# A change to a kernel

A Trainium2 kernel in raw Bass. Each change is traced through the code before it is run; then its result is given, and at the end why.

## The inputs

From the reference program:

~~~python
kernel_name = 'mk_decoder_postln_d1_seqx_r8_d3d1ed'
~~~

The reference program's inputs, by name, type and shape:

~~~text
x: float32 [64, 64, 256]
ctx_2048: float32 [64, 64, 256]
L0_attn_qkv_w: float32 [768, 256]
L0_attn_qkv_b: float32 [768]
L0_attn_out_w: float32 [256, 256]
L0_attn_out_b: float32 [256]
L0_attn_alibi_slopes: float32 [16]
L0_xattn_Wh: float32 [2, 128, 128]
L0_xattn_wg_w: float32 [256, 256]
L0_xattn_wo_w: float32 [256, 256]
L0_xattn_gn_gamma: float32 [256]
L0_xattn_gn_beta: float32 [256]
L0_ffn_gate_w: float32 [64, 256]
L0_ffn_experts_w1: float32 [64, 176, 256]
L0_ffn_experts_w2: float32 [64, 256, 176]
L0_ffn_shared_gate_up: float32 [704, 256]
L0_ffn_shared_down: float32 [256, 352]
~~~

## The kernel

This version passes the check below. Parts that the changes do not touch are left out, as marked.

~~~python
from contextlib import ExitStack
import math
import numpy as np
import concourse.bass as bass
from concourse import mybir
F32 = mybir.dt.float32
BF16 = mybir.dt.bfloat16
I32 = mybir.dt.int32
U32 = mybir.dt.uint32
ACT = mybir.ActivationFunctionType
ALU = mybir.AluOpType
AX = mybir.AxisListType.X
P = 128
B, S, D = 64, 64, 256
T = B * S
NT = T // P
H, HD = 16, 16
VD = HD + 1
RH = 2
E, I, K = 64, 176, 6
IC = I // 2
SH = 2 * I
SC = 3
# ... lines 24 to 36 left out
RANKED = 16
BACKS = 6
ALONE = 1
SHELVED = ("wqkv", "wout", "wht", "wh", "wg", "wo", "sgu")
# ... lines 41 to 47 stand in the diff
W1 = 2 * (IM + IQ)
UW = W1 + 2 * D
QUAD_CREDIT = {"ux_evac": 4, "silu_done": 5, "y_evac": 6}
CREDIT = 6
def decoder_layer(nc, a, out):
    listd = nc.dram_tensor("expert_rows", ((BLOCKS + 1) * P, ROW), F32, kind="Internal").ap()
    yd = nc.dram_tensor("expert_results", (T * K, D), F32, kind="Internal").ap()
    with ExitStack() as ctx:
# ... lines 56 to 58 left out
        def sem(name):
            if name not in sems:
                sems[name] = ctx.enter_context(nc.semaphore(name))
            return sems[name]
        def ev(name, t):
            n = PER_TILE.get(name, 1)
            return sem(name), (t + 1 + CREDIT) * n
        def paged(step, t):
            return sem("page_steps"), (t + CREDIT) * len(PAGE) + PAGE.index(step) + 1
        def clipped(name, t):
            return ev(name, min(t, NT - 1) if isinstance(t, int) else t)
        def half(name, t, h):
            return sem(name), (t + CREDIT) * 2 + h + 1
        def credit(eng, *names):
            for name in names:
                eng.sem_inc(sem(name), QUAD_CREDIT.get(name, CREDIT) * PER_TILE.get(name, 1))
        def drain(lags, ways, since, until=None):
            deep = -(-max(l for l, _ in lags) // ways) * ways
            for s in range(NT + since, NT + (deep if until is None else until)):
                for l, f in lags:
                    if 0 <= s - l < NT:
                        f((s - l) // ways, (s - l) % ways)
        def tiles(eng, lags, ways=2, until=None, ahead=0, since=0):
            deep = max(ahead, -(-max(l for l, _ in lags) // ways) * ways)
            for s in range(since, deep):
                for l, f in lags:
                    if s - l >= 0:
                        f((s - l) // ways, (s - l) % ways)
            with eng.Fori(0, (NT - deep) // ways) as i:
                for r in range(ways):
                    for l, f in lags:
                        f(i + (deep + r - l) // ways, (r - l) % ways)
            drain(lags, ways, 0, until)
# ... lines 92 to 96 left out
        def product(step):
            return sem("table_products"), ("taken", "starts", "first", "page", "ranked", "order").index(step) + 1
        def table_step(step):
            return sem("table_steps"), ("pages", "own_b", "list", "first_page", "found").index(step) + 1
        def expert_of(group, v):
            return (group & (E - 1)) + ((group >> (4 + 2 * v)) & 3) if v else group & (E - 1)
        def quad(name, q):
            return sem(name), (q + 1 + QUAD_CREDIT[name]) * PER_TILE.get(name, 1)
        def page_evac(q, v):
            return sem("y_evac"), (q + QUAD_CREDIT["y_evac"]) * 4 + v + 1
# ... lines 107 to 110 left out
        def quads(eng, lags, looked_up=(), table=None, per=1, top=1 << 12, deep=4, looped=None, begin=None, last=None):
# ... lines 112 to 133 left out
            ahead = {}
# ... lines 135 to 221 left out
        bias = part([H, S])
# ... lines 223 to 262 left out
        pair_ve, pair_rt, pair_nm, pair_rs, pair_sh = ([sb(f"pair_{n}{u}", [P, 2]) for u in range(2)]
                                                       for n in ("ve", "rt", "nm", "rs", "sh"))
        fill, after, offset, need, jump, base, place, current = (
            sb(n, [P, E]) for n in ("fill", "after", "offset", "need", "jump", "base", "place", "current"))
# ... lines 267 to 270 left out
        ones_f = sb("ones_f", [P, E])
# ... lines 272 to 292 left out
        th = [p_flat[u][:, 0, 0:SC * P].rearrange("p (c n) -> p c n", c=SC) for u in range(2)]
        sg = [p_flat[u][:, 1, 0:SC * P].rearrange("p (c n) -> p c n", c=SC) for u in range(2)]
        sh = [pt[u][:, 0:SC, :] for u in range(2)]
# ... lines 296 to 341 left out
        ps_x2t, ps_g, ps_u = bank(5), bank(6, SC), bank(7, SC)
# ... lines 343 to 374 left out
        def at(stage, t, ways=2):
            stage(t // ways, t % ways)
        def two(stage):
            return lambda k, u: stage(2 * k + u // 2, u % 2)
# ... lines 379 to 390 left out
        def _(sp):
# ... lines 392 to 426 left out
            def when_free(e, slots, loaded, copied):
# ... lines 428 to 430 left out
                sp.wait_ge(sem(copied), done + 4 * CREDIT)
# ... lines 432 to 486 left out
            sp.wait_ge(sem("y_evac"), units * 8 + 4 * QUAD_CREDIT["y_evac"])
# ... lines 488 to 497 left out
        def _(pe):
# ... lines 499 to 533 left out
            def prob_transpose(h):
                def stage(k, u):
# ... lines 536 to 538 left out
                    pe.wait_ge(*half("pt_evac", t + h - 1, 1 - h))
# ... lines 540 to 543 left out
                    q.then_inc(sem("pt_ready"), 1)
                return stage
            def out_project(k, u):
                t = 2 * k + u
                pe.wait_ge(*ev("ot_evac", t))
                pe.wait_ge(*clipped("s_read", t + 2))
# ... lines 550 to 569 left out
            def out_transpose(k, u):
                t = 2 * k + u
                pe.wait_ge(*ev("o_norm", t))
                pe.wait_ge(*clipped("v_evac", t + 2))
# ... lines 574 to 576 left out
            def attend(k, u):
                t = 2 * k + u
                pe.wait_ge(*ev("pt_evac", t))
# ... lines 580 to 587 left out
            def b_transpose(k, u):
                t = 2 * k + u
                pe.wait_ge(*ev("ln1_done", t))
                pe.wait_ge(*clipped("s_read", t + 4))
# ... lines 592 to 604 left out
            def b_scores(k, u):
# ... lines 606 to 608 left out
                pe.wait_ge(*clipped("s_read", t + 6))
# ... lines 610 to 675 left out
            def c_z_gate(k, u):
                c_gate(k, u)
                c_z(k, u)
            def c_out(k, u):
                t = 2 * k + u
                pe.wait_ge(*ev("z_evac", t))
                pe.wait_ge(*ev("gn_done", t - 1))
# ... lines 683 to 685 left out
            def c_transpose(k, u):
                t = 2 * k + u
                pe.wait_ge(*ev("gn_done", t))
# ... lines 689 to 692 left out
            def c_project(k, u):
# ... lines 694 to 699 left out
            def x2_transpose(k, u):
                t = 4 * k + u
                pe.wait_ge(*ev("ln2_done", t))
                pe.wait_ge(*ev("x2t_evac", t - 1))
# ... lines 704 to 706 left out
            def router(k, u):
                t = 2 * k + u
                pe.wait_ge(*ev("x2t_evac", t))
# ... lines 710 to 713 left out
            def ranks(k, u):
                t = 2 * k + u
                pe.wait_ge(*ev("mask_done", t))
# ... lines 717 to 719 left out
            def shared_up(g):
                ps = (ps_g, ps_u)[g]
                def stage(k, u):
                    t = 2 * k + u
                    if g == 0:
                        pe.wait_ge(*ev("x2t_evac", t))
                        pe.wait_ge(*ev("sg_done", t - 1))
                    else:
                        pe.wait_ge(*ev("sh_done", t - 1))
# ... lines 729 to 733 left out
                    q.then_inc(sem("gu_ready"), 1)
                return stage
            def shared_down(k, u):
                t = 2 * k + u
                pe.wait_ge(*ev("sh_done", t))
                pe.wait_ge(*ev("xsh_done", t - 1))
                pe.wait_ge(*clipped("ln2_sum", t + 3))
                for m in range(SC):
                    q = pe.matmul(ps_sd, sh[u][:, m, :], sdn[:, m, :], start=m == 0, stop=m == SC - 1)
# ... lines 743 to 746 left out
            at(c_out, 0)
            at(c_z_gate, 1, 4)
            at(c_transpose, 0)
            at(c_out, 1)
            at(c_z_gate, 2, 4)
            at(c_project, 0)
            at(c_transpose, 1)
            at(c_out, 2)
            at(c_z_gate, 3, 4)
            at(c_project, 1)
            at(x2_transpose, 0, 4)
            at(c_transpose, 2)
            at(router, 0)
            at(c_out, 3)
            at(c_z_gate, 4, 4)
            at(ranks, 0)
            at(c_project, 2)
            at(x2_transpose, 1, 4)
            at(c_transpose, 3)
            at(router, 1)
# ... lines 767 to 773 stand in the diff
            pe.matmul(ps_taken, kept_pages[:], ident[:, 0:NT], start=True, stop=True).then_inc(sem("table_products"), 1)
            pe.wait_ge(*table_step("pages"))
            pe.matmul(ps_start, tri_f[0:E, 0:E], pages_of, start=True, stop=True)
            pe.matmul(ps_cum, pages_of, tri_f[0:E, 0:E + 1], start=True, stop=True).then_inc(sem("table_products"), 1)
            shared_up(0)((NT - 1) // 2, (NT - 1) % 2)
            pe.wait_ge(*table_step("own_b"))
            for h in range(2):
                pe.matmul(ps_exp[h * E:(h + 1) * E, :], ones_f[0:E, :], before_b, start=True, stop=True)
# ... lines 782 to 790 left out
            pe.matmul(ps_order, ones_f[0:ORD, :], found, start=True, stop=True).then_inc(sem("table_products"), 1)
# ... lines 792 to 803 left out
            def b_down_last(k, u):
                q = 2 * k + u
                pe.wait_ge(*quad("silu_done", q))
                pe.wait_ge(*quad("y_evac", q - 2))
                pe.wait_ge(*ev("w2_copied", q))
# ... lines 809 to 814 left out
                pe.wait_ge(*quad("y_evac", q - 1))
                for t in range(2, 6):
                    sum_front(t)
                pe.wait_ge(*quad("y_evac", q))
# ... lines 819 to 837 left out
            def b_down(k, u):
                q = 2 * k + u
                pe.wait_ge(*quad("silu_done", q))
                pe.wait_ge(*quad("y_evac", q - 1))
                pe.wait_ge(*ev("w2_copied", q))
# ... lines 843 to 847 left out
            def b_up(k, u):
                q = 2 * k + u
                pe.wait_ge(*quad("ux_evac", q))
                pe.wait_ge(*quad("silu_done", q - 1))
                pe.wait_ge(*ev("w1_copied", q))
# ... lines 853 to 861 left out
                m.then_inc(sem("h_ready"), 1)
# ... lines 863 to 866 left out
                m.then_inc(sem("h_ready"), 1)
# ... lines 868 to 885 left out
        @block.scalar
        def _(act):
            load_consts(act, "qkv_consts", qkv_consts[1:])
            load_consts(act, "bias_consts", bias_consts)
# ... lines 890 to 896 stand in the diff
            act.wait_ge(sem("vbd_zeroed"), 6)
            def load_xt(k, u):
                t = 2 * k + u
                if not isinstance(t, int) or t >= 2:
                    act.wait_ge(*ev("v_ready", t - 2))
                    load(act, xt[u][:], a["x_t"][:, bass.ds(t * P, P)].rearrange("(c p) n -> p c n", p=P), f"xt_ld{u}")
            def norm_apply(name, t, u, src, dst=None):
                act.wait_ge(*ev(name + "_rstd", t))
                _, _, _, _, rs, y = ln[name, u]
                act.activation(y[:] if dst is None else dst, src, ACT.Identity, bias=shift[name, u][1][:],
                               scale=rs[:]).then_inc(sem(name + "_done"), 1)
# ... lines 908 to 911 left out
            def q_evac(k, u):
# ... lines 913 to 915 left out
                for m in range(2):
                    q = act.activation(qt[u][:, m, :], ps_q[m], ACT.Identity, bias=bqs[:, m:m + 1], scale=float(HD) ** -0.5)
                q.then_inc(sem("q_evac"), 1)
            def exps(k, u):
                t = 2 * k + u
                act.wait_ge(*ev("centred", t))
                act.activation(prob[u][:], prob[u][:], ACT.Exp).then_inc(sem("exp_done"), 1)
            def pt_evac(h):
                def stage(k, u):
# ... lines 925 to 927 left out
                    act.wait_ge(*half("pt_ready", t, h))
                    act.activation(pt[u][:, 4 * h:4 * h + 4, :], ps_pt, ACT.Copy).then_inc(sem("pt_evac"), 1)
# ... lines 930 to 943 left out
            def ot_evac(k, u):
# ... lines 945 to 947 left out
                for c in range(2):
                    q = act.activation(ot[u][:, c, :], ps_ot[:, c, :], ACT.Identity, bias=bv[:, c:c + 1])
# ... lines 950 to 954 left out
            tiles(act, [(3, exps), (2, v_evac), (2, q_evac), (7, xbt_evac), (3, pt_evac(0)), (0, load_xt), (6, apply1),
                        (3, pt_evac(1)), (4, ot_evac)], until=1)
# ... lines 957 to 960 left out
            at(pt_evac(0), NT - 2)
            at(pt_evac(1), NT - 2)
# ... lines 963 to 966 left out
            at(pt_evac(0), NT - 1)
            at(ot_evac, NT - 2)
            at(pt_evac(1), NT - 1)
# ... lines 970 to 979 left out
            def z_evac(k, u):
                t = 2 * k + u
                act.wait_ge(*ev("zw_ready", t))
                act.wait_ge(*ev("co_ready", t - 2))
                act.activation(zt[u][:], ps_z, ACT.Copy).then_inc(sem("z_evac"), 1)
            def w_evac(k, u):
                t = 2 * k + u
# ... lines 987 to 999 stand in the diff
                act.wait_ge(*ev("pair_done", t))
                act.activation(ln["gn", u][5][:], ps_co, ACT.Identity, bias=pair_sh[u][:, 0:1],
                               scale=pair_rs[u][:, 0:1]).then_inc(sem("gn_done"), 1)
# ... lines 1003 to 1009 stand in the diff
                act.activation(row[u][:, D + K:D + 2 * K], slot(places, t), ACT.Copy)
                act.wait_ge(*ev("pair_done", t + 2))
                own = u % 2
                act.activation(row[u][:, 0:D], ln["ln2", u % 2][0][:], ACT.Identity, bias=pair_sh[own][:, 1:2],
                               scale=pair_rs[own][:, 1:2]).then_inc(sem("ln2_done"), 1)
            def scale_shift(k, u):
# ... lines 1016 to 1018 left out
                for c in range(2):
                    q = act.activation(yt[u][:, c, :], ps_ct[:, c, :], ACT.Identity, bias=beta[:, c:c + 1],
                                       scale=gamma[:, c:c + 1])
                q.then_inc(sem("yt_done"), 1)
            def x2t_evac(k, u):
                t = 2 * k + u
                act.wait_ge(*ev("x2t_ready", t))
                act.wait_ge(*ev("gu_ready", t - 2))
                act.activation(x2t[u][:], ps_x2t, ACT.Copy).then_inc(sem("x2t_evac"), 1)
            def lg_evac(k, u):
                t = 2 * k + u
                act.wait_ge(*ev("lg_ready", t))
                act.wait_ge(*ev("rest_done", t - 2))
                act.activation(lg[u][:, 0:E], ps_lg, ACT.Copy).then_inc(sem("lg_evac"), 1)
            def top6_negative(k, u):
# ... lines 1034 to 1036 left out
                act.activation(ntop[u][:], top[u][:, 0:1], ACT.Copy, scale=-1.0).then_inc(sem("ntop_done"), 1)
            def above_top(k, u):
                t = 4 * k + u
                act.wait_ge(*ev("ntop_done", t))
                act.activation(slot(above, t), top[u % 2][:, 0:K], ACT.Exp, bias=ntop[u % 2][:])
                act.activation(row[u][:, D + 2 * K:ROW], top[u % 2][:, 0:K], ACT.Exp, bias=ntop[u % 2][:])\
                   .then_inc(sem("above_done"), 1)
            def top6_float(k, u):
# ... lines 1045 to 1086 stand in the diff
            at(z_evac, 4)
# ... lines 1088 to 1099 stand in the diff
            act.wait_ge(sem("tables"), 1)
            def load_rows(k, u, *pages_of_two):
                q = 2 * k + u
                if isinstance(k, int) and q == 0:
# ... lines 1104 to 1106 left out
                act.wait_ge(*ev("uplace_done", q - 2))
# ... lines 1108 to 1112 left out
            def y_evac(k, u, ps=ps_y):
# ... lines 1114 to 1116 left out
                for v in range(4):
                    act.activation(uy[:, 4 * u + v, :], ps[v], ACT.Identity, scale=uweight[u][:, v:v + 1])\
                       .then_inc(sem("y_evac"), 1)
            def y_evac_last(k, u):
                y_evac(k, u, ps_last)
            def silu(k, u):
                q = 2 * k + u
                act.wait_ge(*ev("y_ready", q - 2))
                act.wait_ge(*half("h_ready", q, 0))
                act.activation(uhr[:, 2 * u:2 * u + 2, :], ps_hr.rearrange("p (b n) -> p b n", b=2), ACT.Silu)
                act.wait_ge(*half("h_ready", q, 1))
                act.activation(uhm[:, 4 * u:4 * u + 4, :], ps_hm.rearrange("p (b n) -> p b n", b=4), ACT.Silu)\
                   .then_inc(sem("silu_done"), 1)
            quads(act, [(5, y_evac), (0, load_rows), (3, silu)], (load_rows,), order, 2, 1 << 16, 6, page_rounds,
                  [(5, y_evac), (3, silu), (0, load_rows)], {y_evac: y_evac_last})
            def root3(k, u):
# ... lines 1133 to 1136 left out
                act.activation(ve[:], mv[:, 1:2], ACT.Sqrt, bias=eps[:, 0:1]).then_inc(sem("ln3_root"), 1)
# ... lines 1138 to 1144 left out
            act.preload_act_table(ACT.Sqrt)
            tiles(act, [(0, root3), (2, apply3), (2, store_e)], ways=4)
# ... lines 1147 to 1149 left out
        def _(pool):
# ... lines 1151 to 1159 left out
            def rstd(name, col, ways=2):
                def stage(k, u):
# ... lines 1162 to 1164 left out
                    pool.tensor_tensor(ve[:], mv[:, 1:2], eps[:, col:col + 1], ALU.add).then_inc(sem(name + "_var"), 1)
                    pool.wait_ge(*ev(name + "_var", t))
                    pool.wait_ge(*ev(name + "_done", t - ways))
                    pool.tensor_tensor(rs[:], ve[:], mhalf[:], ALU.pow)
                    nm, sh_ = shift[name, u]
                    pool.tensor_tensor(nm[:], mv[:, 0:1], minus[:], ALU.mult).then_inc(sem(name + "_pow"), 1)
                    pool.wait_ge(*ev(name + "_pow", t))
                    pool.tensor_tensor(sh_[:], nm[:], rs[:], ALU.mult).then_inc(sem(name + "_rstd"), 1)
                return stage
            def add_bias(k, u):
# ... lines 1175 to 1177 left out
                pool.tensor_tensor(xnb[u][:], xn[u][:], bout[:], ALU.add).then_inc(sem("xnb_done"), 1)
            tiles(pool, [(0, add_bias), (2, rstd("ln1", 0))])
# ... lines 1180 to 1202 left out
            for t in range(ALONE, NT):
                own = back[t % BACKS]
                pool.wait_ge(*back_landed(t))
                for j in (1, 2):
                    pool.tensor_tensor(own[:, 0, :], own[:, 0, :], own[:, j, :], ALU.add).then_inc(sem("back_added"), 1)
# ... lines 1208 to 1212 left out
        def _(dve):
# ... lines 1214 to 1220 left out
                for par in range(2):
                    own = vbd[u][par * S:(par + 1) * S].rearrange("p b (g a d) -> p b g a d", a=2, d=VD)
                    dve.memset(own[:, :, :, par, HD:VD], 1.0).then_inc(sem("vbd_zeroed"), 1)
            dve.memset(sdn[0:32, 2, :], 0.0).then_inc(sem("zeroed"), 1)
# ... lines 1225 to 1231 stand in the diff
            for h in range(H):
                q = dve.scalar_tensor_tensor(bias[:, h, :], rel[:], slopes[:, h:h + 1], causal[:], ALU.mult, ALU.add)
            q.then_inc(sem("bias_done"), 1)
            dve.wait_ge(sem("qkv_consts"), n_qkv)
            dve.wait_ge(sem("bias_done"), 1)
            dve.wait_ge(sem("zeroed"), 4)
            def norm_stats(name, t, u, src, ways=2):
                norm_sums(name, t, u, src)
                norm_mean(name, t, u, ways)
            def norm_sums(name, t, u, src):
                dve.bn_stats(ln[name, u][1][:], src).then_inc(sem(name + "_stat"), 1)
            def norm_mean(name, t, u, ways=2):
                _, st, mv, _, _, _ = ln[name, u]
                dve.wait_ge(*ev(name + "_stat", t))
                dve.wait_ge(*ev(name + "_done", t - ways))
                settle(dve)
                dve.bn_aggr(mv[:], st[:]).then_inc(sem(name + "_mv"), 1)
            def o_inverse(k, u):
# ... lines 1250 to 1252 left out
                dve.reciprocal(rinv[u][:], ps_o.rearrange("p (h d) -> p h d", d=VD)[:, :, HD]).then_inc(sem("rinv_done"), 1)
            def o_norm(k, u):
# ... lines 1255 to 1257 left out
                dve.tensor_tensor(on[u][:].rearrange("p (h d) -> p h d", h=H),
                                  ps_o.rearrange("p (h d) -> p h d", d=VD)[:, :, 0:HD],
                                  rinv[u][:].unsqueeze(2).to_broadcast([P, H, HD]), ALU.mult)\
                   .then_inc(sem("o_norm"), 1)
            def k_evac(k, u):
# ... lines 1263 to 1265 left out
                for m in range(2):
                    q = dve.scalar_tensor_tensor(kt[u][:, m, :, :], ps_k[m].unsqueeze(1).to_broadcast([P, 2, P]),
                                                 bqk[:, 2 + m:3 + m], kpar[:].unsqueeze(2).to_broadcast([P, 2, P]),
                                                 ALU.add, ALU.mult)
                q.then_inc(sem("k_evac"), 1)
            def residual1(k, u):
# ... lines 1272 to 1275 left out
                dve.tensor_tensor(ln["ln1", u][0][:], ps_r, xnb[u][:], ALU.add).then_inc(sem("ln1_sum"), 1)
# ... lines 1277 to 1282 left out
            def softmax(k, u):
                t = 2 * k + u
                dve.wait_ge(*ev("s_ready", t))
                dve.wait_ge(*ev("pt_ready", t - 2))
                dve.tensor_tensor(prob[u][:].rearrange("p (g r) s -> p g (r s)", g=4), ps_s,
                                  bias[:].rearrange("p (g r) s -> p g (r s)", g=4), ALU.add)\
# ... lines 1289 to 1303 left out
            def keep_a(k, u):
# ... lines 1305 to 1310 left out
                dve.tensor_tensor(adiag[:], adiag[:], ps_a, ALU.add).then_inc(sem("a_kept"), 1)
# ... lines 1312 to 1351 left out
            dve.tensor_tensor(araw[:], ps_ad, decay[:], ALU.mult).then_inc(sem("araw_done"), 1)
# ... lines 1353 to 1355 left out
            for b in range(2):
                half_ = slice(b * S, (b + 1) * S)
                dve.scalar_tensor_tensor(abd[half_, :, half_], araw[half_, :, :], -1.0, afloor[half_, :, :],
                                         ALU.mult, ALU.max)\
                   .then_inc(sem("abd_done"), 1)
            dve.wait_ge(sem("first_consts"), n_first)
            dve.scalar_tensor_tensor(tri[:], ident[:], float(CHOSEN), tri_f[:], ALU.mult, ALU.add).then_inc(sem("zeroed"), 1)
            dve.memset(fill[:], 0.0)
            dve.memset(kept_pages[:], 0.0)
            dve.memset(ones_f[:], 1.0)
            for u in range(2):
                dve.memset(lg[u][:, E:E + 2], HUGE)
                dve.memset(topm[u][:, K:8], HUGE)
                dve.memset(pair_ve[u][:], 1.0)
                dve.memset(pair_nm[u][:], 0.0)
            dve.memset(pages[1][:], float((E - 1) * P))
            dve.tensor_scalar(current[:], iota_e[:, 0:E], float(P), None, ALU.mult).then_inc(sem("pages_begun"), 1)
            dve.wait_ge(sem("pages_begun"), 1)
            dve.wait_ge(sem("zeroed"), 5)
            def pair_in(name, col, ahead):
                def stage(k, u):
                    t = 4 * k + u
# ... lines 1378 to 1397 stand in the diff
                dve.wait_ge(*ev("pair_rstd", t))
                dve.tensor_tensor(pair_sh[u][:], pair_nm[u][:], pair_rs[u][:], ALU.mult).then_inc(sem("pair_done"), 1)
            def pair_shift(k, u):
                pair_product(4 * k + u, u % 2)
# ... lines 1402 to 1407 left out
            def gated(k, u):
# ... lines 1409 to 1412 left out
                dve.tensor_tensor(gt[u][:], yt[u][:], wt[u][:], ALU.mult).then_inc(sem("gt_done"), 1)
            def residual2(k, u):
# ... lines 1415 to 1417 left out
                dve.wait_ge(*ev("ln2_done", t - 2))
                dve.tensor_tensor(r[:], ps_cr, slot(xall, t), ALU.add).then_inc(sem("ln2_sum"), 1)
# ... lines 1420 to 1431 left out
            def top6_only(k, u):
                t = 2 * k + u
                dve.wait_ge(*ev("top_done", t))
                dve.tensor_copy(topm[u][:, 0:K], top[u][:, 0:K]).then_inc(sem("topm_done"), 1)
# ... lines 1436 to 1440 left out
            def top6_out(k, u):
                t = 2 * k + u
                dve.wait_ge(*ev("topm_done", t))
                settle(dve)
                dve.match_replace(rest[u][:], topm[u][:], lg[u][:], -HUGE).then_inc(sem("rest_done"), 1)
# ... lines 1446 to 1449 left out
            def top6_mask(k, u):
                t = 2 * k + u
                dve.wait_ge(*ev("rest_done", t))
                dve.wait_ge(*ev("rank_ready", t - 2))
                dve.tensor_scalar(chosen[u][:], rest[u][:, 0:E], -HUGE / 2, None, ALU.is_le).then_inc(sem("mask_done"), 1)
            def page_offsets(k, u):
# ... lines 1456 to 1458 left out
                dve.tensor_tensor(offset[:], ps_before, fill[:], ALU.add)
                dve.tensor_tensor(after[:], ps_total, fill[:], ALU.add).then_inc(sem("rank_read"), 1)
            def page_need(k, u):
                dve.wait_ge(*ev("rank_read", 2 * k + u))
                dve.tensor_scalar(need[:], after[:], float(P), float(P), ALU.is_gt, ALU.mult).then_inc(sem("page_steps"), 1)
            def page_start(k, u):
                t = 2 * k + u
                dve.wait_ge(*paged("need", t))
                dve.tensor_tensor_scan(pages[u][:], ones_f[:], need[:], pages[1 - u][:, E - 1:E], ALU.mult, ALU.add)                   .then_inc(sem("page_steps"), 1)
            def page_filled(k, u):
# ... lines 1469 to 1475 stand in the diff
            def page_taken(k, u):
                t = 2 * k + u
                dve.scalar_tensor_tensor(taken_now[:], after[:], float(P), pages[u][:], ALU.is_gt, ALU.mult)\
                   .then_inc(sem("page_steps"), 1)
            def page_base(k, u):
                t = 2 * k + u
                dve.wait_ge(*paged("beyond", t))
                dve.scalar_tensor_tensor(base[:], current[:], float(P), jump[:], ALU.add, ALU.max).then_inc(sem("page_steps"), 1)
            def page_place(k, u):
                dve.wait_ge(*paged("base", 2 * k + u))
                dve.tensor_tensor(place[:], offset[:], base[:], ALU.add).then_inc(sem("page_steps"), 1)
            def page_moved(k, u):
                t = 2 * k + u
                dve.wait_ge(*paged("taken", t))
                dve.tensor_tensor(current[:], current[:], taken_now[:], ALU.max).then_inc(sem("page_steps"), 1)
            def page_kept(k, u):
                t = 2 * k + u
                dve.wait_ge(*paged("taken", t))
                dve.scalar_tensor_tensor(kept_pages[:], taken_now[:], ident[:, bass.ds(t, 1)], kept_pages[:], ALU.mult, ALU.add)\
                   .then_inc(sem("page_steps"), 1)
            def page_top(k, u):
                dve.wait_ge(*paged("place", 2 * k + u))
                settle(dve)
                dve.max(top_place[:], place[:]).then_inc(sem("page_steps"), 1)
            def destinations(k, u):
                t = 4 * k + u
                dve.wait_ge(*paged("top", t))
                if not isinstance(k, int) or k > 0:
                    dve.wait_ge(*rows_landed(k - 1, u))
                dve.tensor_scalar(dest[u][:], top_place[:, 0:K], float(-CHOSEN - P), None, ALU.add).then_inc(sem("dest_done"), 1)
            def shared_gate(k, u):
# ... lines 1507 to 1519 stand in the diff
                q.then_inc(sem("ranked"), 1)
                dve.wait_ge(sem("ranked"), ranks[0])
            def pick(dst, x, y, op):
                ranked(dve.tensor_tensor(dst, x, y, op))
                return dst
            def rank_experts():
# ... lines 1526 to 1535 left out
                third = pick(aside[11][:, 0:NT], pick(aside[12][:, 0:NT], bd, ae, ALU.min), cf, ALU.min)
                second = pick(aside[13][:, 0:NT], be, ad, ALU.min)
                ranked(dve.tensor_reduce(ranked_p[:, 1:2], third, AX, ALU.max))
                ranked(dve.tensor_reduce(ranked_p[:, 0:1], second, AX, ALU.max))
                assert ranks[0] == RANKED
            def add_shared(k, u):
                t = 4 * k + u
                if isinstance(t, int) and t == NT - 3:
                    rank_experts()
                dve.wait_ge(*ev("sd_ready", t))
                dve.wait_ge(*ev("ln2_done", t))
                dve.tensor_tensor(slot(xall, t), ps_sd, row[u][:, 0:D], ALU.add).then_inc(sem("xsh_done"), 1)
# ... lines 1548 to 1560 stand in the diff
            at(group_sums, 2)
            at(mean2, 0)
            at(group_mean, 2)
# ... lines 1564 to 1570 stand in the diff
            at(mean2, 1)
            at(pair_in("ln2", 1, 2), 1, 4)
            at(top6, 0)
            at(top6_only, 0)
# ... lines 1575 to 1578 left out
            at(page_offsets, 0)
# ... lines 1580 to 1587 left out
            at(page_kept, 0)
            at(page_top, 0)
            at(destinations, 0, 4)
            at(group_sums, 3)
# ... lines 1592 to 1598 stand in the diff
            at(group_sums, 4)
            at(mean2, 2)
            at(group_mean, 4)
            at(pair_in("ln2", 1, 2), 2, 4)
            at(pair_in("gn", 0, 0), 4, 4)
            at(top6, 1)
            at(top6_only, 1)
            at(top6_out, 1)
            at(top6_mask, 1)
# ... lines 1608 to 1614 stand in the diff
                        (2, pair_in("ln2", 1, 2)), (0, two(group_mean)), (4, two(page_moved)), (4, two(page_kept)),
                        (4, two(page_top)), (0, pair_in("gn", 0, 0)), (3, two(top6)), (4, destinations),
                        (3, two(top6_only)), (3, two(top6_index)), (3, two(top6_out)), (3, two(top6_keep)), (1, two(gated)),
                        (3, two(top6_mask))], 4, until=4, since=5)
# ... lines 1619 to 1626 left out
            done(dve.tensor_reduce(count_of, is_taken, AX, ALU.add))
            dve.tensor_scalar(pages_of, count_of.to_broadcast([E, E]), 1.0, None, ALU.add)\
# ... lines 1629 to 1638 left out
            done(dve.tensor_tensor(cum_t, starts[:, 0:1], pages_of[:, 0:1], ALU.add))
# ... lines 1640 to 1644 left out
            dve.tensor_scalar(page_list[:, 1:ORD], page_list[:, 1:ORD], float(-SPARE * P), None, ALU.add)\
               .then_inc(sem("table_steps"), 1)
            dve.tensor_scalar(page_list[:, 0:1], iota_p[0:E, 0:1], float(P), float(-SPARE * P), ALU.mult, ALU.add)\
# ... lines 1648 to 1651 left out
            done(dve.tensor_scalar(quarter[:, 0:1], ps_cum[0:1, E:E + 1], 7.0, None, ALU.add))
            done(dve.tensor_scalar(units_n[:], quarter[:, 0:1], 3, None, ALU.arith_shift_right))
            dve.tensor_scalar(looped_n[:, 1:2], units_n[:], -3.0, None, ALU.add)
            done(dve.tensor_scalar(looped_n[:, 0:1], units_n[:], -2.0, None, ALU.add))
            dve.sem_inc(sem("counted"), 1)
            dve.wait_ge(*product("page"))
            dve.scalar_tensor_tensor(found, within, iota_p[0:ORD, 0:1], ps_page, ALU.is_equal, ALU.mult)\
               .then_inc(sem("table_steps"), 1)
            add_shared((NT - 2) // 4, (NT - 2) % 4)
            page_rounds = rounds_of(dve)
            dve.wait_ge(*product("order"))
            done(dve.tensor_scalar(order_f[:], ps_order[0:1, :], 1.0 / P, float(SPARE), ALU.mult, ALU.add))
            by_two = order_f[:].rearrange("p (g f) -> p f g", f=2)
            done(dve.scalar_tensor_tensor(order[:], by_two[:, 1, :], 256.0, by_two[:, 0, :], ALU.mult, ALU.add))
            done(dve.tensor_scalar(of_block, ps_exp, float(E - 1), None, ALU.min))
            dve.sem_inc(sem("tables"), 1)
            shared_gate((NT - 1) // 2, (NT - 1) % 2)
# ... lines 1669 to 1671 left out
            for f in (3, 2, 1):
                done(dve.tensor_tensor(steps_f[:], of_group[:, f, :], of_group[:, 0, :], ALU.subtract))
                done(dve.scalar_tensor_tensor(packed_f[:], packed_f[:], 4.0, steps_f[:], ALU.mult, ALU.add))
            done(dve.scalar_tensor_tensor(packed_f[:], packed_f[:], float(E), of_group[:, 0, :], ALU.mult, ALU.add))
# ... lines 1676 to 1679 left out
            def ux_evac(k, u):
                q = 2 * k + u
                dve.wait_ge(*ev("ux_ready", q))
                dve.wait_ge(*half("h_ready", q - 2, 1))
# ... lines 1684 to 1689 left out
            def place_match(k, u):
                q = 2 * k + u
                dve.wait_ge(sem(f"ur_ld{u}"), 64 * (k + 1))
                dve.wait_ge(*half("uplace_done", q - 1, 1))
                dve.tensor_tensor(umatch[:], ur[:, 4 * u:4 * u + 4, D:D + K],
                                  of_block[:, bass.ds(4 * q, 4)].unsqueeze(2).to_broadcast([P, 4, K]), ALU.is_equal)\
                   .then_inc(sem("uplace_done"), 1)
            def place_mul(k, u):
                q = 2 * k + u
                dve.wait_ge(*half("uplace_done", q, 0))
# ... lines 1700 to 1702 left out
                dve.tensor_tensor(uplace[:, :, 0:2, :], umatch[:].unsqueeze(2).to_broadcast([P, 4, 2, K]),
                                  ur[:, 4 * u:4 * u + 4, D + K:ROW].rearrange("p v (a k) -> p v a k", a=2), ALU.mult)\
                   .then_inc(sem("uplace_done"), 1)
            kept = [[dve.alloc_register(f"kept{u}{v}") for v in range(4)] for u in range(2)]
            def copy_up(k, u, group):
                experts = [dve.snap(expert_of(group, v), min_val=0, max_val=E - 1) for v in range(4)]
                dve.wait_ge(*half("h_ready", 2 * k + u - 2, 1))
                dve.wait_ge(sem("w1_ld"), 16 * experts[3] + 16)
                for v, e in enumerate(experts):
                    dve.tensor_copy(uw[:, 4 * u + v, 0:W1], ring1[:, bass.ds(e & (WS1 - 1), 1), :].rearrange("p a n -> p (a n)"))\
                       .then_inc(sem("w1_copied"), 1)
# ... lines 1714 to 1718 left out
            def copy_down(k, u):
# ... lines 1720 to 1722 left out
                for v, e in enumerate(experts):
                    dve.tensor_copy(uw[:, 4 * u + v, W1:UW], ring2[:, bass.ds(e & (WS2 - 1), 1), :].rearrange("p a n -> p (a n)"))\
                       .then_inc(sem("w2_copied"), 1)
            def place_sum(k, u):
                q = 2 * k + u
                dve.wait_ge(*ev("uplace_done", q))
                dve.wait_ge(*ev("uweight_done", q - 2))
                dve.wait_ge(*ev("udest_done", q - 2))
                dve.tensor_reduce(uplace_s[u][:], uplace[:], AX, ALU.add).then_inc(sem("uplaces_done"), 1)
# ... lines 1732 to 1736 left out
            def page_weights(k, u):
                q = 2 * k + u
                dve.wait_ge(*ev("uplaces_done", q))
                dve.wait_ge(*quad("y_evac", q - 2))
# ... lines 1741 to 1758 left out
            def inverse3(k, u):
                t = 8 * k + u
                _, _, mv, ve, rs, _ = ln["ln3", u % 4]
                dve.wait_ge(*ev("ln3_root", t))
                dve.wait_ge(*ev("ln3_done", t - 4))
                dve.reciprocal(rs[:], ve[:]).then_inc(sem("ln3_inverse"), 1)
# ... lines 1765 to 1833 left out
~~~

## The check

Each version is built for the chip and then run in the instruction-level simulator with its race detector on. The run must end, and the outputs must be finite and agree with the reference within bounds. A version can fail by a data race, a semaphore race, a deadlock, NaN or inf, wrong values, a read of memory that it has not written, or a refusal by the build. The simulator fills memory that was never written with NaN and refuses most reads of bytes that still belong to an earlier tile. The race detector takes semaphore waits and drains, with what follows from them, as order. Queue order serves between TensorE's matmuls and transposes, except in the row-tile case below; on another engine it does not order a compute instruction's write after an earlier compute instruction's read, whatever the distance. It also counts as data races, when nothing orders them, two engines on one PSUM bank and 32-partition quadrant, reads included; two matmuls from different row tiles of one tiling mode into one bank and quadrant; and two Pool instructions in which different Q7 cores both read or both write the same 16 partitions, the cores being counted from each operand's start partition. A wait on an engine's compute instruction covers its earlier compute instructions. Most reads of SBUF or PSUM bytes last written under another tensor's name are refused, padding included.

## Change 1, to the kernel above

~~~diff
--- before.py
+++ after.py
@@ -41,7 +41,7 @@
 ORDER = [8 * m + 2 * g + par for g in range(4) for m in range(2) for par in range(2)]
 LN_EPS, GN_EPS = 1e-5, 1e-3
 PAGE = ("need", "start", "filled", "beyond", "taken", "base", "place", "moved", "kept", "top")
-PER_TILE = {"pt_ready": 2, "pt_evac": 2, "w1_copied": 4, "w2_copied": 4, "h_ready": 2, "gu_ready": 2, "uplace_done": 2, "page_steps": len(PAGE), "y_evac": 4}
+PER_TILE = {"pt_ready": 2, "pt_evac": 2, "w1_copied": 4, "w2_copied": 4, "h_ready": 2, "gu_ready": 2, "uplace_done": 2, "page_steps": len(PAGE), "y_evac": 4, "th_done": 3}
 IM = 128
 IR = I - IM
 IQ = 64
@@ -767,7 +767,7 @@
             at(c_out, 4)
             at(shared_up(0), 0)
             at(shared_up(1), 0)
-            tiles(pe, [(0, c_z_gate), (4, two(ranks)), (2, two(c_project)), (3, x2_transpose), (0, two(c_out)),
+            tiles(pe, [(0, c_z_gate), (3, x2_transpose), (4, two(ranks)), (2, two(c_project)), (0, two(c_out)),
                        (1, two(c_transpose)), (3, two(router)), (4, two(but_last(shared_up(0)))), (5, two(shared_down)),
                        (4, two(but_last(shared_up(1))))], 4, until=4, since=5)
             pe.wait_ge(*paged("kept", NT - 1))
@@ -890,7 +890,7 @@
             act.preload_act_table(ACT.Exp)
             credit(act, "v_evac", "ln1_done", "gn_done", "ln2_done", "ln3_done", "q_evac", "exp_done", "pt_evac", "ot_evac", "xbt_evac", "z_evac", "w_evac", "yt_done",
                    "x2t_evac", "lg_evac", "ntop_done", "above_done", "tope_done", "th_done",
-                   "silu_done", "y_evac", "pair_root", "ln3_root")
+                   "silu_done", "y_evac", "pair_log", "pair_rstd", "ln3_root")
             act.wait_ge(sem("qkv_consts"), n_qkv)
             act.activation(bqs[:], bqk[:, 0:2], ACT.Copy, scale=float(HD) ** -0.5).then_inc(sem("bqs_done"), 1)
             act.wait_ge(sem("bqs_done"), 1)
@@ -987,13 +987,18 @@
                 act.wait_ge(*ev("zw_ready", t))
                 act.wait_ge(*ev("gt_done", t - 2))
                 act.activation(wt[u][:], ps_w, ACT.Relu).then_inc(sem("w_evac"), 1)
-            def pair_sqrt(t, u):
+            def log_of_pair(t, u):
                 act.wait_ge(*clipped("gn_ve", t))
                 act.wait_ge(*ev("ln2_ve", t - 2))
-                act.wait_ge(*ev("pair_rstd", t - 2))
-                act.activation(pair_rt[u][:], pair_ve[u][:], ACT.Sqrt).then_inc(sem("pair_root"), 1)
-            def pair_root(k, u):
-                pair_sqrt(2 * k + u, u)
+                act.activation(pair_rt[u][:], pair_ve[u][:], ACT.Ln).then_inc(sem("pair_log"), 1)
+            def inverse_of_pair(t, u):
+                act.wait_ge(*ev("pair_log", t))
+                act.wait_ge(*ev("pair_done", t - 2))
+                act.activation(pair_rs[u][:], pair_rt[u][:], ACT.Exp, scale=-0.5).then_inc(sem("pair_rstd"), 1)
+            def pair_log(k, u):
+                log_of_pair(2 * k + u, u)
+            def pair_inverse(k, u):
+                inverse_of_pair(2 * k + u, u)
             def group_apply(k, u):
                 t = 2 * k + u
                 act.wait_ge(*ev("ct_ready", t - 2))
@@ -1003,7 +1008,8 @@
             def apply2(k, u):
                 t = 4 * k + u
                 if isinstance(t, int) and t >= NT - 2:
-                    pair_sqrt(t + 2, u % 2)
+                    log_of_pair(t + 2, u % 2)
+                    inverse_of_pair(t + 2, u % 2)
                 if not isinstance(k, int) or k > 0:
                     act.wait_ge(*rows_landed(k - 1, u))
                 act.wait_ge(*ev("xsh_done", t - 4))
@@ -1045,42 +1051,48 @@
                 t = 4 * k + u
                 act.wait_ge(*ev("topi_done", t))
                 act.activation(row[u][:, D:D + K], topi[u % 2][:, 0:K], ACT.Copy).then_inc(sem("tope_done"), 1)
-            def th_g(k, u):
+            def third(name, t, step):
+                return sem(name), (t + CREDIT) * 3 + step
+            def gate_exp(k, u):
                 t = 2 * k + u
                 act.wait_ge(*half("gu_ready", t, 0))
                 act.wait_ge(*ev("sg_done", t - 2))
-                act.activation(th[u], ps_g, ACT.Tanh, scale=0.5).then_inc(sem("th_done"), 1)
-            def exp_table(k, u):
-                act.preload_act_table(ACT.Exp)
-            def sqrt_table(k, u):
-                act.preload_act_table(ACT.Sqrt)
-            act.preload_act_table(ACT.Sqrt)
+                act.activation(th[u], ps_g, ACT.Exp, scale=-1.0).then_inc(sem("th_done"), 1)
+            def gate_log(k, u):
+                act.wait_ge(*third("th_done", 2 * k + u, 1))
+                act.activation(th[u], th[u], ACT.Ln, bias=ones_f[:, 0:1]).then_inc(sem("th_done"), 1)
+            def gate_sigmoid(k, u):
+                act.wait_ge(*third("th_done", 2 * k + u, 2))
+                act.activation(th[u], th[u], ACT.Exp, scale=-1.0).then_inc(sem("th_done"), 1)
+            act.preload_act_table_set("natural_log_exp_and_others")
             at(z_evac, 0)
             at(w_evac, 0)
-            at(pair_root, 0)
+            at(pair_log, 0)
+            at(pair_inverse, 0)
             at(z_evac, 1)
             at(group_apply, 0)
             at(w_evac, 1)
             at(scale_shift, 0)
-            at(pair_root, 1)
+            at(pair_log, 1)
+            at(pair_inverse, 1)
             at(z_evac, 2)
             at(group_apply, 1)
             at(w_evac, 2)
             at(scale_shift, 1)
-            at(pair_root, 2)
+            at(pair_log, 2)
+            at(pair_inverse, 2)
             at(apply2, 0, 4)
             at(group_apply, 2)
             at(x2t_evac, 0)
             at(z_evac, 3)
             at(w_evac, 3)
             at(lg_evac, 0)
-            exp_table(0, 0)
             at(scale_shift, 2)
             at(top6_negative, 0)
             at(above_top, 0, 4)
             at(top6_float, 0, 4)
-            sqrt_table(0, 0)
-            at(pair_root, 3)
+            at(pair_log, 3)
+            at(pair_inverse, 3)
             at(apply2, 1, 4)
             at(group_apply, 3)
             at(x2t_evac, 1)
@@ -1088,12 +1100,15 @@
             at(w_evac, 4)
             at(lg_evac, 1)
             at(scale_shift, 3)
-            exp_table(0, 0)
-            at(th_g, 0)
-            sqrt_table(0, 0)
-            tiles(act, [(1, two(pair_root)), (3, apply2), (0, two(z_evac)), (1, two(group_apply)), (4, two(top6_negative)), (3, two(x2t_evac)),
+            at(pair_log, 4)
+            at(gate_exp, 0)
+            at(pair_inverse, 4)
+            at(gate_log, 0)
+            at(gate_sigmoid, 0)
+            tiles(act, [(3, apply2), (0, two(z_evac)), (1, two(group_apply)), (4, two(top6_negative)), (3, two(x2t_evac)),
                         (4, top6_float), (0, two(w_evac)), (1, two(scale_shift)), (3, two(lg_evac)),
-                        (4, exp_table), (4, above_top), (4, two(th_g)), (4, sqrt_table)], ways=4, ahead=8, since=5)
+                        (4, above_top), (0, two(pair_log)), (4, two(gate_exp)), (0, two(pair_inverse)), (4, two(gate_log)),
+                        (4, two(gate_sigmoid))], ways=4, ahead=8, since=5)
             act.preload_act_table(ACT.Silu)
             act.wait_ge(sem("counted"), 1)
             page_rounds = rounds_of(act, 6)
@@ -1225,7 +1240,7 @@
             credit(dve, "uweight_done", "k_evac", "s_read", "max_done", "centred", "rinv_done", "o_norm", "ln1_sum",
                    "ln1_stat", "ln1_mv", "mxt_evac", "gn_stat", "gn_mv", "gt_done",
                    "ln2_sum", "ln2_stat", "ln2_mv", "top_done", "topi_done",
-                   "gn_ve", "ln2_ve", "gn_nm", "ln2_nm", "pair_rstd", "pair_done", "topm_done", "rest_done", "mask_done", "page_steps",
+                   "gn_ve", "ln2_ve", "gn_nm", "ln2_nm", "pair_done", "topm_done", "rest_done", "mask_done", "page_steps",
                    "rank_read", "dest_done", "sg_done", "sh_done", "xsh_done", "xb_kept", "a_kept", "ux_evac", "w1_copied", "w2_copied",
                    "udest_done", "uplace_done", "uplaces_done", "ln3_sum", "ln3_stat", "ln3_mv", "ln3_rstd", "ln3_inverse")
             dve.wait_ge(sem("bias_consts"), n_bias)
@@ -1378,20 +1393,13 @@
                     own = (u + ahead) % 2
                     mv = ln[name, u % 2][2]
                     dve.wait_ge(*ev(name + "_mv", t))
-                    dve.wait_ge(*ev("pair_root", t + ahead - 2))
+                    dve.wait_ge(*ev("pair_log", t + ahead - 2))
                     dve.tensor_scalar(pair_ve[own][:, col:col + 1], mv[:, 1:2], (GN_EPS, LN_EPS)[col], None, ALU.add)\
                        .then_inc(sem(name + "_ve"), 1)
                     dve.wait_ge(*ev("pair_done", t + ahead - 2))
                     dve.tensor_scalar(pair_nm[own][:, col:col + 1], mv[:, 0:1], -1.0, None, ALU.mult)\
                        .then_inc(sem(name + "_nm"), 1)
                 return stage
-            def pair_inverse(t, u):
-                dve.wait_ge(*ev("pair_root", t))
-                dve.wait_ge(*clipped("gn_done", t - 2))
-                dve.wait_ge(*ev("ln2_done", t - 4))
-                dve.reciprocal(pair_rs[u][:], pair_rt[u][:]).then_inc(sem("pair_rstd"), 1)
-            def pair_rstd(k, u):
-                pair_inverse(4 * k + u, u % 2)
             def pair_product(t, u):
                 dve.wait_ge(*clipped("gn_nm", t))
                 dve.wait_ge(*ev("ln2_nm", t - 2))
@@ -1469,7 +1477,6 @@
                 dve.tensor_tensor(fill[:], after[:], need[:], ALU.subtract).then_inc(sem("page_steps"), 1)
             def page_beyond(k, u):
                 if isinstance(k, int) and NT - 3 <= 2 * k + u <= NT - 2:
-                    pair_inverse(2 * k + u + 3, (u + 1) % 2)
                     pair_product(2 * k + u + 3, (u + 1) % 2)
                 dve.wait_ge(*paged("start", 2 * k + u))
                 dve.scalar_tensor_tensor(jump[:], offset[:], float(CHOSEN + P), pages[u][:], ALU.is_ge, ALU.mult)                   .then_inc(sem("page_steps"), 1)
@@ -1507,13 +1514,13 @@
                 t = 2 * k + u
                 dve.wait_ge(*ev("th_done", t))
                 dve.wait_ge(*ev("sh_done", t - 2))
-                dve.scalar_tensor_tensor(sg[u], th[u], 1.0, ps_g, ALU.add, ALU.mult).then_inc(sem("sg_done"), 1)
+                dve.scalar_tensor_tensor(sg[u], th[u], 1.0, ps_g, ALU.mult, ALU.mult).then_inc(sem("sg_done"), 1)
             def shared_mul(k, u):
                 t = 2 * k + u
                 dve.wait_ge(*ev("sg_done", t))
                 dve.wait_ge(*ev("gu_ready", t))
                 dve.wait_ge(*ev("sd_ready", t - 2))
-                dve.scalar_tensor_tensor(sh[u], sg[u], 0.5, ps_u, ALU.mult, ALU.mult).then_inc(sem("sh_done"), 1)
+                dve.scalar_tensor_tensor(sh[u], sg[u], 1.0, ps_u, ALU.mult, ALU.mult).then_inc(sem("sh_done"), 1)
             ranks = [0]
             def ranked(q):
                 ranks[0] += 1
@@ -1548,13 +1555,11 @@
             at(group_sums, 0)
             at(group_mean, 0)
             at(pair_in("gn", 0, 0), 0, 4)
-            at(pair_rstd, 0, 4)
             at(pair_shift, 0, 4)
             at(group_sums, 1)
             at(group_mean, 1)
             at(pair_in("gn", 0, 0), 1, 4)
             at(gated, 0)
-            at(pair_rstd, 1, 4)
             at(pair_shift, 1, 4)
             at(residual2, 0)
             at(sums2, 0)
@@ -1564,7 +1569,6 @@
             at(pair_in("ln2", 1, 2), 0, 4)
             at(pair_in("gn", 0, 0), 2, 4)
             at(gated, 1)
-            at(pair_rstd, 2, 4)
             at(pair_shift, 2, 4)
             at(residual2, 1)
             at(sums2, 1)
@@ -1592,7 +1596,6 @@
             at(group_mean, 3)
             at(pair_in("gn", 0, 0), 3, 4)
             at(gated, 2)
-            at(pair_rstd, 3, 4)
             at(pair_shift, 3, 4)
             at(residual2, 2)
             at(sums2, 2)
@@ -1608,7 +1611,7 @@
             at(top6_index, 1)
             at(top6_keep, 1)
             at(gated, 3)
-            tiles(dve, [(1, pair_rstd), (6, add_shared), (1, pair_shift), (5, two(shared_gate)), (4, two(page_offsets)),
+            tiles(dve, [(1, pair_shift), (6, add_shared), (5, two(shared_gate)), (4, two(page_offsets)),
                         (4, two(page_need)), (4, two(page_start)), (5, two(shared_mul)), (4, two(page_filled)),
                         (4, two(page_beyond)), (4, two(page_taken)), (2, two(residual2)), (4, two(page_base)),
                         (2, two(sums2)), (4, two(page_place)), (2, two(mean2)), (0, two(group_sums)),
~~~

### Trace

**Step 1. Hunks in order.**
- `PER_TILE` gains `"th_done": 3`.
- PE `tiles` list: `(3, x2_transpose)` moves ahead of `(4, two(ranks))` and `(2, two(c_project))`. It touches `ps_x2t` and waits on `ln2_done` and `x2t_evac`.
- ACT credits: `pair_root` goes, `pair_log` and `pair_rstd` come. DVE credits lose `pair_rstd`.
- `pair_sqrt` becomes `log_of_pair` (Ln into `pair_rt`) and `inverse_of_pair` (Exp, scale -0.5, into `pair_rs`).
- `apply2` calls both for pairs NT and NT+1.
- `th_g` becomes `gate_exp`, `gate_log` and `gate_sigmoid`, three passes into `th`, the last two in place. One table set is loaded for all.
- ACT prologue and loop: the pair step moves from lag 1 to lag 0, and pair 4 goes to the prologue.
- DVE: `pair_in` waits on `pair_log`. `pair_inverse` and `pair_rstd` go, with waits `pair_root` t, `gn_done` t-2 and `ln2_done` t-4.
- `page_beyond` keeps only `pair_product`. `shared_gate` changes its first operation from `ALU.add` to `ALU.mult`, and `shared_mul` its constant from 0.5 to 1.0.

**Step 2. Arithmetic.** Exp(-0.5·Ln(ve)) is ve^-0.5. Exp(-g), Ln(1 + that), then Exp of the negative gives sigmoid(g). The old product was 0.5·(tanh(g/2)+1)·g·u, which equals sigmoid(g)·g·u, so both constants of 1.0 agree. The `pair_ve` columns not yet filled hold 1.0, whose Ln is 0. The Trainium skill's ScalarE page says `natural_log_exp_and_others` holds exp and ln, and that cheap functions such as relu, copy and identity appear in every set. The prologue and loop use only those.

**Step 3. `th_done` counts.** The credit is 6·3 = 18. `third` for t = 0 gives 19 and 20, and `ev("th_done", 0)` gives 21. `gate_log` and `gate_sigmoid` each wait for the preceding pass, so the in-place read after write is ordered. `gate_exp` at t waits for `sg_done` t-2, the DVE reader of `th[u]`. `ones_f` is memset on DVE before the `gn_ve` increments that ACT has already waited on.

**Step 4. Is `pair_rt[u]` overwritten while the ACT Exp of t-2 still reads it?** Issue order on ACT does not settle this in the detector. `log_of_pair(t)` waits for `gn_ve` t. On DVE, `pair_product(t-2)` has waited for `pair_rstd` t-2 before `pair_in("gn")` issues for t. For pairs 32 and 33 the waits on `ln2_ve` 30 and 31 come after `pair_shift(31)`. Ordered.

**Step 5. The removed waits, for `pair_rs` and `pair_sh`.** Their ACT readers are `group_apply(t-2)` and `apply2(t-4)`.
- `c_out(t)` waits for `gn_done` t-1, and `gn_ve` t follows from `c_out(t)`. So `pair_log` t stands behind `gn_done` t-2.
- `residual2(t-2)` waits for `ln2_done` t-4 before `ln2_ve` t-2, which `log_of_pair(t)` waits for.
- For pair 33, `ln2_ve` 31 depends through the projection on `c_transpose(31)`, which waits for `gn_done` 31.
- `pair_product` waits for `pair_rstd` t and inherits all of this. The DVE reader of `pair_rs` is covered by `pair_done` t-2.

**Step 6. First trips.** `pair_log(4)` in the prologue needs `gn_ve` 4 and `ln2_ve` 2. On PE, `c_out(4)` needs `z_evac` 4 and `gn_done` 3, both issued earlier on ACT. At s = 5 PE runs `c_z_gate(5)`, `x2_transpose(2)`, `ranks(1)`. `x2_transpose(2)` needs `ln2_done` 2, hence `pair_done` 4. That comes from `pair_shift(4)`, first in the DVE list, whose `pair_rstd` 4 is from the ACT prologue. The trip proceeds.

**Step 7. Middle trip, s = 20.** `x2_transpose(17)` needs `apply2(17)`, which needs `pair_done` 19. `pair_shift(19)` stands first on DVE at s = 20, ahead of `page_offsets(16)`, which needs `ranks(16)`. `pair_rstd` 19 was issued by ACT at s = 19. No cycle. `pair_log(20)` waits for `gn_ve` 20, from `c_out(20)`, whose `z_evac` 20 and `gn_done` 19 precede it on ACT.

**Step 8. Last trips: who supplies `pair_done` for pairs 32 and 33?** NT = 4096/128 = 32. `drain` calls a stage only when `0 <= s - l < NT`, so `pair_shift` ends at 31, at s = 32. Pair 32 comes from `page_beyond`: `if isinstance(k, int) and NT - 3 <= 2 * k + u <= NT - 2` holds at tile 29 and calls `pair_product(32, 0)`. `page_beyond` has lag 4, so this is s = 33.

DVE at s = 33 in list order:
- `pair_shift` skipped
- `add_shared(27)`
- `shared_gate(28)`
- `page_offsets(29)`
- `page_need(29)`
- `page_start(29)`
- `shared_mul(28)`
- `page_filled(29)`
- `page_beyond(29)`

So `pair_done` 32 stands behind `page_offsets(29)`, which reads `ps_before` and `ps_total`, the rank products of tile 29. Its wait lines are left out. `page_need(29)` needs its increment of `rank_read` in any case.

**Step 9. PE at s = 33 with the new list.** `c_z_gate` is skipped (33 is not below 32). Next is `x2_transpose(30)`, then `ranks(29)`. The first has `pe.wait_ge(*ev("ln2_done", t))` with t = 30.
- `ln2_done` 30 comes from `apply2(30)` on ACT, after `act.wait_ge(*ev("pair_done", t + 2))`, value 32 + 1 + 6 = 39.
- DVE has then made 32 increments (pairs 0 to 31) over a credit of 6, which is 38. The 39th is `pair_product(32, 0)`.
- That sits behind `page_offsets(29)`, which needs the output of `ranks(29)`.
- `ranks(29)` sits behind `x2_transpose(30)` in the PE queue.

The cycle closes: PE waits on ACT, ACT on DVE, DVE on PE.

**Step 10. Could `ranks(29)` have issued earlier?** The prologue issues `ranks(0)`, and `since=5` starts the list with `ranks(1)` at s = 5, so tile 29 falls at s = 33 only. In the old list `ranks(29)` stood before `x2_transpose(30)`, which let DVE reach `page_beyond(29)`. If the hidden wait of `page_offsets` were weaker, its read of `ps_before` would be unordered with the matmul; the name `rank_ready` and the passing version speak for a full wait.

**Step 11. Weighing.** The values and the buffer reuse hold up. The moved `x2_transpose` is harmless in steady state because `pair_shift` leads the DVE list, but at s = 33 that supply moves behind the rank-dependent page stages. The stall does not depend on timing. The forecast is a deadlock among PE, ACT and DVE in the drain.

Verdict before the run: it deadlocks (chance of passing: 4 in 100).

### Result

The version deadlocked.

~~~text
DeadlockException: Deadlock detected!
simulate(): machine quiescent with 6 timeline(s) still parked — deadlock:
  Core 0: DVE waits for PE, PE waits for ACT, ACT waits for DVE.
  The program has branches, so an instruction said to be still to come may never run.
  Core 0: DVE is stuck at I-8258 (EventSemaphore, just before kernel.py:1467): rank_ready (Sem163) is 35 and must be >= 36. PE I-2823 (Matmult, kernel.py:718) would add 1, but comes 4 instructions after I-2818, where PE is stuck; 2 more instructions would add to it.
  Core 0: PE is stuck at I-2818 (EventSemaphore, just before kernel.py:705): ln2_done (Sem190) is 36 and must be >= 37. ACT I-4526 (Activation, kernel.py:1019) would add 1, but ACT is stuck at it; 1 more instruction would add to it.
  Core 0: ACT is stuck at I-4526 (Activation, kernel.py:1019): pair_done (Sem224) is 38 and must be >= 39. DVE I-8273 (TensorTensor, kernel.py:1407) would add 1, but comes 9 instructions after I-8258, where DVE is stuck; 1 more instruction would add to it.
  Core 0: PL is stuck at I-6136 (EventSemaphore, just before kernel.py:1203): above_done (Sem210) is 35 and must be >= 36. ACT I-4540 (Activation, kernel.py:1048) would add 1, but comes 9 instructions after I-4526, where ACT is stuck; 2 more instructions would add to it.
  Core 0: SP is stuck at I-293 (TensorLoad, kernel.py:442): tables (Sem125) is 0 and must be >= 1. DVE I-8515 (EventSemaphore, just before kernel.py:1517) would add 1, but comes 144 instructions after I-8258, where DVE is stuck.
~~~

## Trying a fix

Step 9 found this cycle: PE's ln2_done 36 of 37 is x2_transpose(30), ACT's pair_done 38 of 39 is apply2(30), and DVE's rank_ready 35 of 36 is page_offsets(29). The repair must issue ranks(29) before x2_transpose(30); the moved PE list entry is the fault.

~~~diff
--- before.py
+++ after.py
@@ -768,5 +768,5 @@
             at(shared_up(0), 0)
             at(shared_up(1), 0)
-            tiles(pe, [(0, c_z_gate), (3, x2_transpose), (4, two(ranks)), (2, two(c_project)), (0, two(c_out)),
+            tiles(pe, [(0, c_z_gate), (4, two(ranks)), (2, two(c_project)), (3, x2_transpose), (0, two(c_out)),
                        (1, two(c_transpose)), (3, two(router)), (4, two(but_last(shared_up(0)))), (5, two(shared_down)),
                        (4, two(but_last(shared_up(1))))], 4, until=4, since=5)
~~~

At s = 33 ranks(29) needs only mask_done 29 from the previous trip, so DVE reaches pair_product(32, 0) and frees apply2(30); pair 33 follows the same way at s = 34. The Ln and Exp passes stay. The risk is a race or a value fault in the new ACT passes that the deadlock hid, chiefly around the removed waits, though the printed waits appear to order their buffers. Chance of passing: 87 in 100.

The patched version passed the check.

The run confirms that the restored PE order ends the deadlock and passes the check; it was not run on a chip. The patch cures the fault. It takes back the whole PE reorder, including the place of `x2_transpose` ahead of `c_project`, which the cycle does not involve. The forecast's "must issue" is too strong: by the printed waits, making pairs 32 and 33 on DVE ahead of `page_offsets(29)` and `page_offsets(30)` would break the cycle as well; that was not tried. The forecast's "needs only mask_done 29" holds for the printed wait of `ranks`; lines 717 to 719 are left out, so that was partly a guess.

## Why change 1 failed

The rule comes from the code and the message: each engine's stream meets its waits in program order, so an increment queued behind a wait that needs it never comes. Before the change, `(4, two(ranks))` stood ahead of `(3, x2_transpose)`, so PE issued the rank products of tile 29 before it waited for `ln2_done` 30. The same waits on semaphores would never be met on a chip, so it would hang too; not run.

The trace in hindsight. The forecast of the trace was right, and steps 8 and 9 decided it. Recounting the loop gives `ranks(29)`, `x2_transpose(30)` and `page_beyond(29)` all at s = 33, and `page_beyond(30)` one step later for pair 33. Steps 8 and 10 rested on the left-out wait of `page_offsets`; the message settles it as `rank_ready` 36, which is 29+1+6. The patched version keeps the Ln and Exp path, the removed waits and the three-step `th_done`, so the values and buffer reuse argued in steps 2 to 5 hold in the simulator.

To carry over. When a stage is moved ahead of another in one engine's software-pipelined list, trace the drain trips as well as a middle one. A product that another engine supplies early in steady state may, for the last tiles, be made inside a later stage that needs the stage just overtaken.
